# A change to a kernel

A Trainium2 kernel in raw Bass. Each change is traced through the code before it is run; then its result is given, and at the end why.

## The inputs

From the reference program:

~~~python
kernel_name = 'mk_early_fusion_d1_tok_img768_r4_ad33c6'
~~~

The reference program's inputs, by name, type and shape:

~~~text
x: float32 [4, 3, 64, 64]
txt: float32 [4, 128, 192]
L0_tok_W0: float32 [64, 48]
L0_tok_b0: float32 [64]
L0_tok_W1: float32 [64, 192]
L0_tok_b1: float32 [64]
L0_tok_W2: float32 [64, 768]
L0_tok_b2: float32 [64]
L0_tok_Wf: float32 [192, 192]
L0_tok_bf: float32 [192]
L0_tok_idx0: int32 [4096]
L0_tok_idx1: int32 [1024]
L0_tok_idx2: int32 [256]
L0_attn_in_proj_w: float32 [384, 192]
L0_attn_conv_w: float32 [192, 1, 4]
L0_attn_conv_b: float32 [192]
L0_attn_dt_w: float32 [192, 192]
L0_attn_dt_b: float32 [192]
L0_attn_B_w: float32 [16, 192]
L0_attn_C_w: float32 [16, 192]
L0_attn_A_log: float32 [192, 16]
L0_attn_D_param: float32 [192]
L0_attn_out_w: float32 [192, 192]
L0_attn_ln_g: float32 [192]
L0_attn_ln_b: float32 [192]
L0_ffn_Wr: float32 [8, 192]
L0_ffn_Wi: float32 [8, 768, 192]
L0_ffn_bi: float32 [8, 768]
L0_ffn_Wo: float32 [8, 192, 768]
L0_ffn_bo: float32 [8, 192]
~~~

## The kernel

This version passes the check below. Parts that the changes do not touch are left out, as marked.

~~~python
from contextlib import ExitStack
import concourse.bass as bass
import numpy as np
from concourse import mybir
F32 = mybir.dt.float32
BF16 = mybir.dt.bfloat16
I32 = mybir.dt.int32
U32 = mybir.dt.uint32
ALU = mybir.AluOpType
ACT = mybir.ActivationFunctionType
AX_X = mybir.AxisListType.X
P = 128
NB = 4
C = 192
CB = C - P
NJ = 3
L = NJ * P
NT = NJ * NB
EMB = 64
# ... lines 20 to 23 left out
S = 16
K = 4
U = 2 * L
E = 8
# ... lines 28 to 32 left out
W_E = W_DN + FC * C + 2
# ... lines 34 to 40 left out
TOPK = 2
NTOK = NB * L
NX = 4
MT = (TOPK * NTOK + E * (P - 1)) // P
# ... lines 45 to 47 left out
C_ID = 0
C_UP = C_ID + P
C_ROW = C_UP + P
# ... lines 51 to 55 left out
C_TOK = C_IOTA + P
C_PAD = C_TOK + TOPK * NT
C_EPS = C_PAD + 1
C_LOG = C_EPS + 1
N_CST = C_LOG + len(LOG1P_PAIRS)
H_W, H_CB, H_DTB, H_D, H_A = 0, 4, 5, 6, 7
N_CH = H_A + S
def constants():
    c = np.zeros((P, N_CST), np.float32)
    c[:, C_ID:C_ID + P] = np.eye(P)
    c[:, C_UP:C_UP + P] = np.triu(np.ones((P, P)), 1)
    for pair in range(2):
        for part in range(3):
            for s in range(S):
                c[64 * pair + S * part + s, C_ROW + S * pair + s] = 1
        c[64 * pair + S:64 * pair + 3 * S, C_NEG] = -1
        c[64 * pair + 2 * S:64 * pair + 3 * S, C_NEG + 1] = -1
    c[:, C_E8:C_E8 + E] = np.arange(E)
    c[:, C_M12:C_M12 + NT] = P * np.arange(NT)
    c[:, C_MASK:C_MASK + E * NT] = (np.arange(E * NT) % NT != 0)
    c[:, C_IOTA:C_IOTA + P] = np.arange(P)
# ... lines 77 to 83 stand in the diff
def interpolation(n_in, copies):
    pos = np.clip((np.arange(N_IMG) + 0.5) * (n_in / N_IMG) - 0.5, 0, n_in - 1)
    lo = np.floor(pos).astype(int)
    hi = np.minimum(lo + 1, n_in - 1)
    m = np.zeros((n_in, N_IMG), np.float32)
    m[lo, np.arange(N_IMG)] += 1 - (pos - lo)
    m[hi, np.arange(N_IMG)] += pos - lo
    out = np.zeros((copies, n_in, copies, N_IMG), np.float32)
    for k in range(copies):
        out[k, :, k] = m
    return out.reshape(copies * n_in, copies, N_IMG)
def build(nc, d, out):
    with ExitStack() as ctx:
        def sb(name, shape, dt=F32):
            return ctx.enter_context(nc.sbuf_tensor(name, shape, dt))
        def sem(name):
            return ctx.enter_context(nc.semaphore(name))
        cst = sb("cst", [P, N_CST])
        gidx = sb("gidx", [P, G0 + G1 + G2], I32)
# ... lines 103 to 113 left out
        bo = sb("bo", [P, C])
        w_all = sb("w_all", [P, E * W_E])
        h_tok = sb("h_tok", [P, NJ, NB, C])
        xn = sb("xn", [P, NJ, NB, C])
        x_cm = sb("x_cm", [P, 6 * (L + K - 1)])
        u_cm = sb("u_cm", [P, 6 * L])
        z_cm = sb("z_cm", [P, 6 * L])
        dt_cm = sb("dt_cm", [P, 6 * L])
        dtu_cm = sb("dtu_cm", [P, 6 * L])
# ... lines 123 to 129 left out
        b_parts = sb("b_parts", [P, 2, L], BF16)
        a_neg = sb("a_neg", [P, 2, S])
        ones_sq = sb("ones_sq", [P, P])
        stats = sb("stats", [P, NB, 6])
        mv = sb("mv", [P, 3, NT, 2])
        std = sb("std", [P, 3, NT])
        rstd = sb("rstd", [P, 3, NT])
        gate = sb("gate", [P, TOPK, NT])
        gtmp = sb("gtmp", [P, 2, NT])
        tiles = sb("tiles", [P, E])
        ends = sb("ends", [P, E])
        first = sb("first", [P, E])
        logit = sb("logit", [P, NT, E])
# ... lines 143 to 149 stand in the diff
        def early(parts, n):
            nonlocal taken
            taken += n
            assert taken <= (E - LATE) * W_E
            return w_all[0:parts, taken - n:taken]
        g0 = early(P, G0 * 12).rearrange("p (d r) -> p d r", d=G0)
        g1 = early(P, G1 * 48).rearrange("p (d r) -> p d r", d=G1)
        g2 = early(P, G2 * 192).rearrange("p (d r) -> p d r", d=G2)
        r0 = early(P, 384)
        r1 = early(P, 384)
        t0 = early(48, 1024)
        t1 = early(96, 512)
        t2 = early(48, 1024)
# ... lines 163 to 172 left out
        def scan_buffer(n):
# ... lines 174 to 176 left out
            return w_all[:, late - n:late]
# ... lines 178 to 191 left out
        def table(parts, *dims):
            nonlocal used
            size = int(np.prod(dims))
# ... lines 195 to 200 left out
        idf = table(P, NT, TOPK)
        pad_at = table(P, MT)
        hot = table(P, TOPK, NT, E)
# ... lines 204 to 207 left out
        pos_k = table(P, TOPK, NT, E)
        slot_f = table(P, TOPK * NT)
        slot_i = table(P, 3, TOPK * NT).bitcast(I32)
        digit = table(P, 2, TOPK * NT)
        tcmp = table(1, MT, E)
        tex = table(1, MT)
        xf = x_cm[:, 0:NT * C].rearrange("p (t c) -> p t c", t=NT)
        x_in = dt_cm[:, 0:NX * CW].rearrange("p (n c) -> p n c", n=NX)
        xe = u_cm[:, 512:1024].rearrange("p (n c) -> p n c", n=2)
        hid = [u_cm[:, 1024:1792], z_cm[:, 0:F]]
        y_out = u_cm[:, 1792:1792 + 2 * C].rearrange("p (n c) -> p n c", n=2)
        w_now = [x_cm[:, 0:W_E], y_cm[:, 0:W_E]]
        at_lo = [z_cm[:, 0:NT * P].rearrange("p (t s) -> p t s", t=NT),
                 dtu_cm[:, 0:NT * P].rearrange("p (t s) -> p t s", t=NT)]
        at_hi = dtu_cm[:, 1536:1536 + TOPK * NT * MT].rearrange("p (k t m) -> p k t m", k=TOPK, t=NT)
# ... lines 223 to 229 stand in the diff
        u3, z3, dt3, dtu3, y3 = (q3(t[:, 0:6 * L]) for t in (u_cm, z_cm, dt_cm, dtu_cm, y_cm))
# ... lines 231 to 237 stand in the diff
        ld_tok = sem("ld_tok")
        ld_in = sem("ld_in")
        ld_mix = sem("ld_mix")
        ld_exp = sem("ld_exp")
        gath12 = sem("gath12")
        gath0 = [sem("gath0_0"), sem("gath0_1")]
        dve_set = sem("dve_set")
        rearr = sem("rearr")
        coarse_ps = sem("coarse_ps")
        coarse_sb = sem("coarse_sb")
        patch_ps = sem("patch_ps")
        patch_sb = sem("patch_sb")
        fine_ps = sem("fine_ps")
# ... lines 251 to 303 left out
        route = sem("route")
        gate_e = sem("gate_e")
        cnt_ps = sem("cnt_ps")
        tok_ps = sem("tok_ps")
        gt_ps = sem("gt_ps")
        gt_rdy = sem("gt_rdy")
        bo_ps = sem("bo_ps")
        h_final = sem("h_final")
        x_sent = sem("x_sent")
        xin_l = [sem(f"xin_l{q}") for q in range(NX)]
        xe_ps = sem("xe_ps")
        xe_rdy = sem("xe_rdy")
        up_rdy = sem("up_weights")
        dn_rdy = sem("down_weights")
        up_ps = sem("up_ps")
        hid_rdy = sem("hid_rdy")
# ... lines 320 to 335 stand in the diff
            return (t3[:, 0:NB, lo:hi].rearrange("p (b k) n -> p b k n", b=2), t3[:, NB:6, lo:hi])
        def width(n):
            return RUNS[n][1] - RUNS[n][0]
        def chunk(t3, j):
            return t3[:, :, P * j:P * j + P]
        def dt_bank(n):
            w = width(n)
            return (ps[:, 4:6, 0:2 * w].rearrange("p b (k n) -> p b k n", k=2),
                    ps[:, 3 if n < 2 else 4, 0:2 * w].rearrange("p (k n) -> p k n", k=2))
        def xt_bank(n):
            return (7, 6) if n < 2 else (4, 5)
        def bc_bank(n):
            return ps[:, 2 if n < 2 else 5, 0:2 * width(n)]
# ... lines 349 to 364 left out
        def expert_loop(eng, step):
            for i in range(NX):
                step(i, i)
            with eng.Fori(1, (MT - 2) // NX) as m:
                for q in range(NX):
                    step(m * NX + q, q)
            for i in range(NX * ((MT - 2) // NX), MT):
                step(i, i % NX)
# ... lines 373 to 384 left out
        def _(sp):
            sp.dma_start(gidx[:, :], d["gidx"]).then_inc(ld_idx, 16)
            sp.dma_start(h_tok[:, 2, :, :], d["txt"].rearrange("b p c -> p b c")).then_inc(h_ready, 16)
            sp.dma_start(cst[:, :], d["cst"]).then_inc(ld_cst, 16)
            sp.dma_start(ip_a[:, :], d["ip_a"]).then_inc(ld_in, 16)
            for half in range(2):
                sp.dma_start(ip_b[CB * half:CB * half + CB, :], d["ip_b"]).then_inc(ld_in, 16)
            for dst, src in ((chan[:, :, :], d["chan"]), (w1T, d["w1T"]), (w2T, d["w2T"]), (w0T, d["w0T"]),
                             (b12[:, :], d["b12"]), (b0[:, :], d["b0"]), (wf_hi, d["wf_hi"]), (wf_lo, d["wf_lo"]),
                             (i12[0:64, :], d["i1"][0:64, 0:N_IMG]), (i12[64:80, :], d["i2"][0:16, 0:N_IMG])):
                sp.dma_start(dst, src).then_inc(ld_tok, 16)
            sp.dma_start(dw[:, :, :], d["dw"]).then_inc(ld_tok, 16)
            for dst, src in ((bc[:, :, 0:3 * S], d["bc"][:, :, 0, 0:3 * S]), (bc[:, :, 3 * S:4 * S], d["bc"][:, :, 1, 0:S]),
                             (ow[:, :, :], d["ow"]), (wr[:, :, :], d["wr"]), (bo[:, :], d["bo"])):
                sp.dma_start(dst, src).then_inc(ld_mix, 16)
            sp.dma_start(ln_gb[:, :, :], d["ln_gb"].to_broadcast([P, 2, C])).then_inc(ld_mix, 16)
            def store_c(n):
                sp.wait_ge(bc_copied, n + 1)
                lo, hi = RUNS[n]
                for j in range(lo // P, (hi - 1) // P + 1):
                    a, b = max(lo, P * j), min(hi, P * j + P)
                    for half in range(2):
                        sp.dma_start(c_dram.rearrange("(j s) (b t) -> j s b t", j=NJ, b=NB)
# ... lines 408 to 410 left out
            def broadcast_c(at):
                r = at % RING
                if at >= RING:
                    sp.wait_ge(hc_rdy, at - RING + 1)
                sp.dma_start(c_sb[r][:, 0:4 * P], c_dram[at:at + 1, :].to_broadcast([P, 4 * P])).then_inc(c_ready[r], 16)
                for half in range(2):
                    sp.dma_start(c_sb[r][64 * half:64 * half + 64, 4 * P:6 * P],
                                 c_dram[at:at + 1, 2 * P * half:2 * P * half + 2 * P].to_broadcast([64, 2 * P]))\
                        .then_inc(c_ready[r], 16)
            def load_expert(e, piece, pieces):
                w = W_E // pieces
                at = W_E * e + w * piece
                sp.dma_start(w_all[:, at:at + w], d["w_all"][:, at:at + w]).then_inc(ld_exp, 16)
            def send_rows(j):
                sp.wait_ge(xf_rdy, j + 1)
                for c0, c1, src in ((0, C, 0), (C, CW, P)):
                    sp.dma_start(x_dram.rearrange("(b j p) c -> j p b c", b=NB, j=NJ)[j, :, :, c0:c1],
# ... lines 428 to 430 left out
            sp.wait_ge(c_stored, 16 * 4)
# ... lines 432 to 434 left out
            for at in range(RING, STEPS):
                if at == S - 3:
                    store_c(2)
                if at == S:
                    sp.wait_ge(c_stored, 16 * 8)
                broadcast_c(at)
                if at > S and at % S == 13:
                    send_rows(at // S - 1)
                if at == S:
                    sp.wait_ge(xt_ready, 6)
                if at >= S and at % 2 and piece < PIECES * (E - LATE):
                    load_expert(piece // PIECES, piece % PIECES, PIECES)
                    piece += 1
            while piece < PIECES * (E - LATE):
                load_expert(piece // PIECES, piece % PIECES, PIECES)
                piece += 1
            sp.wait_ge(summed, STEPS)
            for e in range(E - LATE, E - 1):
                load_expert(e, 0, 1)
# ... lines 454 to 469 stand in the diff
            def gather(dst, table, col, signal):
                pool.indirect_dma_start(dst, None, d[table], bass.IndirectOffsetOnAxis(
                    ap=gidx[:, col:col + 1].bitcast(U32), axis=0)).then_inc(signal, 16)
            for n in range(G2):
                gather(g2[:, n, :], "pix2", G0 + G1 + n, gath12)
            for n in range(G1):
                gather(g1[:, n, :], "pix1", G0 + n, gath12)
            for n in range(G0):
                gather(g0[:, n, :], "pix0", n, gath0[n // GROUP])
            pool.wait_ge(ld_mix, 16 * N_MIX)
            def add_shift(n):
                pool.wait_ge(xn_ready, n + 1)
                nc.gpsimd.tensor_tensor(h_tok[:, JS[n], :, :], h_tok[:, JS[n], :, :],
                                        ln_gb[:, 1:2, :].to_broadcast([P, NB, C]), ALU.add).then_inc(hb_rdy, 1)
# ... lines 484 to 498 left out
            for k in range(TOPK):
                nc.gpsimd.tensor_tensor(what[:, k, :, 0, :], at_hi[:, k, :, :],
                                        cst[:, C_TOK + NT * k:C_TOK + NT * (k + 1)].rearrange("p (t o) -> p t o", o=1)
                                        .to_broadcast([P, NT, MT]), ALU.mult)
                nc.gpsimd.tensor_tensor(what[:, k, :, 1, :], at_hi[:, k, :, :],
                                        gate[:, k, :].rearrange("p (t o) -> p t o", o=1).to_broadcast([P, NT, MT]),
                                        ALU.mult).then_inc(whats, 1)
            pool.wait_ge(route, ROUTE_TOKENS)
            pool.wait_ge(x_sent, 16 * 2 * NJ)
            def fetch(i):
                pool.indirect_dma_start(x_in[:, i % NX, :], None, x_dram, bass.IndirectOffsetOnAxis(
                    ap=tok_in[:, i:i + 1].bitcast(U32), axis=0)).then_inc(xin_l[i % NX], 16)
            for i in range(NX):
                fetch(i)
            for i in range(MT):
                if i + NX < MT:
                    pool.wait_ge(xe_ps, i + 1)
                    fetch(i + NX)
# ... lines 517 to 531 stand in the diff
                pe.wait_ge(rearr, 1)
                for b in range(NB):
                    mm = nc.tensor.transpose(ps[0:96, 0, P * b:P * b + P], r1[:, 96 * b:96 * b + 96], ident)
                mm.then_inc(coarse_ps, 1)
                for n in range(G2):
                    for b in range(NB):
                        mm = nc.tensor.transpose(ps[0:48, 1 + n, P * b:P * b + P], g2[:, n, 48 * b:48 * b + 48], ident)
                mm.then_inc(coarse_ps, 1)
            def coarse_levels():
                pe.wait_ge(ld_tok, 16 * N_TOK)
                pe.wait_ge(coarse_sb, 3)
                for kh in range(2):
                    nc.tensor.matmul(ps[0:EMB, 0, 0:256], w1T[:, kh, :], t1[:, 256 * kh:256 * kh + 256],
                                     start=(kh == 0), stop=(kh == 1))
                for k in range(GROUP):
                    mm = nc.tensor.matmul(ps[EMB:2 * EMB, 1, 0:64], w2T[:, k, :], t2[:, 64 * k:64 * k + 64],
                                          start=(k == 0), stop=(k == GROUP - 1))
                mm.then_inc(coarse_ps, 1)
            def coarse_rows():
                pe.wait_ge(coarse_sb, 5)
                pe.wait_ge(z_ready, 1)
                for b in range(NB):
                    o = ps[:, 6 + b // 2, C * (b % 2):C * (b % 2) + C]
                    nc.tensor.matmul(o[0:64, :], y12t[0:64, 64 * b:64 * b + 64], wf_hi[0:64, :], start=True, stop=True)
                    mm = nc.tensor.matmul(o[64:80, :], y12t[64:128, 16 * b:16 * b + 16], wf_hi[64:128, :],
                                          start=True, stop=True)
                mm.then_inc(coarse_ps, 1)
            def patch_transposes(jt):
# ... lines 560 to 563 left out
                for b in range(NB):
                    mm = nc.tensor.transpose(ps[0:48, patch_bank(jt)[0], P * b:P * b + P],
                                             r0[:, 48 * (NB * jt + b):48 * (NB * jt + b) + 48], ident)
                mm.then_inc(patch_ps, 1)
# ... lines 568 to 583 left out
            def fused_tokens(jt):
                pe.wait_ge(fine_sb, jt + 1)
                for b in range(NB):
                    mm = nc.tensor.matmul(ps[:, patch_bank(jt)[2] + b // 2, C * (b % 2):C * (b % 2) + C],
                                          ycat_lo[:, P * b:P * b + P], wf_lo, start=False, stop=True, skip_group_check=True)
                mm.then_inc(fused_ps, 1)
            def norm_transposes(n):
# ... lines 591 to 598 left out
                for i in range(2):
                    for pair in range(2):
                        hb = CB * pair
                        mm = nc.tensor.matmul(ps[hb:hb + CB, b64, P * i:P * i + P], xn[:, j, 2 * pair + i, P:C], ident,
                                              start=True, stop=True)
                mm.then_inc(xt_ps, 1)
            def project(xz, bank, n):
# ... lines 606 to 619 left out
                for pair in range(2):
                    hb = CB * pair
                    mm = nc.tensor.matmul(out_high[pair], ip_b[hb:hb + CB, high], xt_b[hb:hb + CB, :],
                                          start=False, stop=True, skip_group_check=True)
                return mm
# ... lines 625 to 636 left out
            def dt_low(n):
# ... lines 638 to 641 left out
                for pair in range(2):
                    hb = 64 * pair
                    mm = nc.tensor.matmul(o[pair], dw[hb:hb + 64, 1, 0:P], u_rows(pair, n)[1],
                                          start=False, stop=True, skip_group_check=True)
                mm.then_inc(dt_ps, 1)
            def dt_high_and_bc(n):
# ... lines 648 to 659 left out
                for k in range(2):
                    for pair in range(2):
                        hb = 64 * pair
                        mm = nc.tensor.matmul(two(ps[hb:hb + 64, bank[k], 0:2 * width(n)]), w[k][1][hb:hb + 64],
                                              u_rows(pair, n)[1], start=False, stop=True, skip_group_check=True)
                    mm.then_inc(dt_ps if k == 0 else bc_ps, 1)
            def keep_warm(n, bank):
                for _ in range(n):
                    nc.tensor.matmul(ps[:, bank, 0:256], ident, cst[:, 0:256], start=True, stop=True)
            pe.wait_ge(ld_cst, 16)
            keep_warm(WARM["input weights"], 0)
# ... lines 671 to 675 left out
            keep_warm(WARM["coarse levels"], 4)
# ... lines 677 to 682 left out
            keep_warm(WARM["fine patches"], 0)
# ... lines 684 to 687 left out
            keep_warm(WARM["normed rows"], 0)
# ... lines 689 to 691 left out
            keep_warm(WARM["convolution"], 0)
# ... lines 693 to 734 left out
            def out_projection(j, i):
# ... lines 736 to 740 left out
                for b in (i, 2 + i):
                    hb = 64 * (b // 2)
                    mm = nc.tensor.matmul(attn_rows(b), y3[hb:hb + 64, 4 + i, P * j:P * j + P], ow[hb:hb + 64, 1, :],
                                          start=False, stop=True, skip_group_check=True)
                if i == 1:
                    mm.then_inc(attn_ps, 1)
            def router_transposes(j):
# ... lines 748 to 750 left out
                for i in range(2):
                    for pair in range(2):
                        hb = CB * pair
                        mm = nc.tensor.matmul(ps[hb:hb + CB, 5, P * i:P * i + P], xf[:, NB * j + 2 * pair + i, P:C], ident,
                                              start=True, stop=True)
                mm.then_inc(xft_ps, 1)
            def router_logits(j, i):
# ... lines 758 to 763 left out
                for pair in range(2):
                    hb = 64 * pair
                    mm = nc.tensor.matmul(o[pair], xft_b[hb:hb + 64, P * i:P * i + P], wr[hb:hb + 64, 1, :],
                                          start=False, stop=True)
                if i == 1:
                    mm.then_inc(logit_ps, 1)
            def filler():
                nc.tensor.matmul(ps[:, 7, 256:512], ident, cst[:, 0:256], start=False, stop=True, skip_group_check=True)
            pe.wait_ge(dve_set, 6)
            skip_term(0)
            for _ in range(WARM["first step"]):
# ... lines 775 to 812 left out
                    elif s not in (2, 4):
                        filler()
                if at >= 2 and (n == 0 or s != 2):
                    sum_states(at - 2)
            sum_states(STEPS - 2)
            residual_rows(2)
            sum_states(STEPS - 1)
            for i in range(2):
                out_projection(2, i)
            keep_warm(WARM["router's rows"], 0)
            router_transposes(2)
            for i in range(2):
                router_logits(2, i)
# ... lines 826 to 840 stand in the diff
                for t in range(NT):
                    mm = nc.tensor.matmul(ps[:, 7, 0:2 * MT], at_lo[k][:, t, :],
# ... lines 843 to 849 stand in the diff
                if is_at_least(i, 2):
                    pe.wait_ge(xe_rdy, i - 1)
                for c in range(2):
                    mm = nc.tensor.transpose(ps[:, p, P * c:P * c + P], x_in[:, q, P * c:P * c + P], ident)
                mm.then_inc(xe_ps, 1)
            def up(i, p):
                pe.wait_ge(xe_rdy, i + 1)
                pe.wait_ge(up_rdy, i + 1)
                if is_at_least(i, 2):
                    pe.wait_ge(hid_rdy, i - 1)
                w = w_now[p]
                for f in range(FC):
                    nc.tensor.matmul(ps[:, 2 + 2 * p + f // 3, P * (f % 3):P * (f % 3) + P],
                                     w[:, W_UA + P * f:W_UA + P * f + P], xe[:, p, 0:P],
                                     start=(f % 3 == 0), stop=False, skip_group_check=True)
                for f in range(FC // 2):
                    for half in range(2):
                        r = slice(CB * half, CB * half + CB)
                        mm = nc.tensor.matmul(ps[:, 2 + 2 * p + half, P * f:P * f + P],
                                              w[r, W_UB + P * f:W_UB + P * f + P], xe[r, p, P:2 * P],
                                              start=False, stop=True, skip_group_check=True)
                mm.then_inc(up_ps, 1)
            def down(i, p):
                pe.wait_ge(hid_rdy, i + 1)
                pe.wait_ge(dn_rdy, i + 1)
                if is_at_least(i, 2):
                    pe.wait_ge(y_rdy, i - 1)
                for f in range(FC):
                    mm = nc.tensor.matmul(ps[:, 6 + p, 0:C], hid[p][:, P * f:P * f + P],
                                          w_now[p][:, W_DN + C * f:W_DN + C * f + C], start=(f == 0), stop=(f == FC - 1))
                mm.then_inc(down_ps, 1)
            x_transposed(0, 0)
            x_transposed(1, 1)
            up(0, 0)
            def expert_tile(i, q):
                p = q % 2
                if is_below(i, MT - 2):
                    x_transposed(i + 2, (q + 2) % NX)
                if is_below(i, MT - 1):
# ... lines 889 to 907 stand in the diff
                act.wait_ge(gath12, 16 * (G2 + G1))
                nc.scalar.activation(r1.rearrange("p (b d c) -> p d b c", b=NB, d=G1),
                                     g1.rearrange("p d (b c) -> p d b c", b=NB), ACT.Copy).then_inc(rearr, 1)
            def load_table(func):
                nc.scalar.activation(warm_act[:, :], cst[:, C_EPS:C_EPS + 1], func)
            def coarse_transposed():
                act.wait_ge(coarse_ps, 1)
                nc.scalar.activation(t1.rearrange("p (k b t) -> p b k t", k=2, b=NB),
                                     ps[0:96, 0, :].rearrange("p (b k t) -> p b k t", b=NB, k=2), ACT.Copy)\
                    .then_inc(coarse_sb, 1)
                act.wait_ge(coarse_ps, 2)
                for n in range(G2):
                    nc.scalar.activation(t2[:, 512 * n:512 * n + 512].rearrange("p (k b t) -> p b k t", k=8, b=NB),
# ... lines 921 to 947 left out
            def fused_tokens(jt):
                act.wait_ge(fused_ps, jt + 1)
                o = patch_bank(jt)[2]
                nc.scalar.activation(h_tok[:, jt, :, :].rearrange("p (h b) c -> p h (b c)", h=2), ps[:, o:o + 2, 0:2 * C],
                                     ACT.Copy).then_inc(fused_sb, 1)
            def deviation(n):
# ... lines 954 to 956 left out
                nc.scalar.activation(std[:, norm, t], mv[:, norm, t, 1], ACT.Sqrt, bias=cst[:, C_EPS:C_EPS + 1])\
# ... lines 958 to 992 left out
            def squares_of(n, start=0, stop=len(LOG1P_PAIRS)):
# ... lines 994 to 996 left out
                for i in range(start, stop):
                    nc.scalar.activation(packed(squares[i], n, 6), dt3[:, :, RUNS[n][0]:RUNS[n][1]], ACT.Square,
                                         bias=cst[:, C_LOG + i:C_LOG + i + 1]).then_inc(square_rdy, 1)
# ... lines 1000 to 1018 left out
            for g in range(2):
                ins = nc.scalar.activation(diag[:, g, :], ident, ACT.Copy, scale=chan[:, g, H_D:H_D + 1])
            ins.then_inc(diag_rdy, 1)
# ... lines 1022 to 1120 left out
            nc.scalar.activation(gate_t, ps[:, 7, 0:NJ * P], ACT.Copy).then_inc(gt_rdy, 1)
            nc.scalar.activation(std[:, 0, 0:1], std[:, 0, 1:2], ACT.Gelu)
            def hidden(i, p):
# ... lines 1124 to 1126 left out
                for f in range(FC):
                    ins = nc.scalar.activation(hid[p][:, P * f:P * f + P],
                                               ps[:, 2 + 2 * p + f // 3, P * (f % 3):P * (f % 3) + P],
                                               ACT.Gelu, bias=w_now[p][:, W_BI + f:W_BI + f + 1])
                ins.then_inc(hid_rdy, 1)
            act.wait_ge(route, ROUTE_SCALES)
            hidden(0, 0)
            def expert_tile(i, q):
                p = q % 2
                if is_below(i, MT - 1):
                    hidden(i + 1, 1 - p)
                act.wait_ge(down_ps, i + 1)
                if is_at_least(i, 2):
                    act.wait_ge(y_sent, 16 * (i - 1))
                nc.scalar.activation(y_out[:, p, :], ps[:, 6 + p, 0:C], ACT.Copy,
                                     scale=gate_s[:, bass.ds(i, 1)]).then_inc(y_rdy, 1)
            expert_loop(act, expert_tile)
        @block.vector
        def _(dve):
# ... lines 1146 to 1149 left out
            def scan_constants():
                rows = cst[:, C_ROW:C_ROW + 2 * S].rearrange("p (u s) -> p u s", u=2)
                v.tensor_copy(pick[:, 0:2, :, :].rearrange("p u s c -> p (u s) c"),
                              cst[:, C_ROW:C_ROW + 2 * S].rearrange("p (n o) -> p n o", o=1)
                              .to_broadcast([P, 2 * S, P])).then_inc(dve_set, 1)
                for half in range(2):
                    v.tensor_copy(pick[:, 2, :, 64 * half:64 * half + 64],
                                  rows[:, half, :].rearrange("p (s o) -> p s o", o=1).to_broadcast([P, S, 64]))\
                        .then_inc(dve_set, 1)
                v.memset(ones_sq[:, :], 1.0).then_inc(dve_set, 1)
                for r in range(RING):
                    ins = v.memset(segments(decay[:, r, :])[:, :, 0:2], 0.0)
                ins.then_inc(dve_set, 1)
            groups = 0
            inverses = 0
            def means(src):
                nonlocal groups
                norm, j = NORMS[groups]
                for b in range(NB):
                    ins = v.bn_stats(stats[:, b, :], src[b])
                ins.then_inc(ln_step, 1)
                groups += 1
                dve.wait_ge(ln_step, groups)
                for b in range(NB):
                    ins = v.bn_aggr(mv[:, norm, NB * j + b, :], stats[:, b, :])
                ins.then_inc(mean_rdy, 1)
# ... lines 1176 to 1186 left out
            def input_means(n):
# ... lines 1188 to 1191 left out
                means([h_tok[:, JS[n], b, :] for b in range(NB)])
            def input_norm(n):
                j = JS[n]
                inverse()
                for b in range(NB):
                    ins = normalise(0, xn[:, j, b, :], h_tok[:, j, b, :], NB * j + b)
                ins.then_inc(xn_ready, 1)
            def linear(n):
                for g in range(2):
                    dve.wait_ge(abs_rdy, 2 * n + g + 1)
                    v.tensor_scalar(run_of(dtu3, n)[g], dt_bank(n)[g], chan[:, g, H_DTB:H_DTB + 1], 0.0,
                                    ALU.add, ALU.max).then_inc(linear_rdy, 1)
            def convolution(n):
                dve.wait_ge(x_out, n + 1)
                lo, hi = RUNS[n]
                for g, q in ((0, slice(0, NB)), (1, slice(NB, 6))):
# ... lines 1208 to 1211 left out
                    for k in range(K - 1):
                        dve.wait_ge(conv_step, at + k + 1)
                        v.scalar_tensor_tensor(y, x3[:, q, lo + k:hi + k], chan[:, g, H_W + k:H_W + k + 1], y,
                                               ALU.mult, ALU.add).then_inc(conv_step, 1)
            def split(n):
                lo, hi = RUNS[n]
                part = b_parts[:, :, lo:hi]
                rows, low = packed(bc_rows, n, 2), packed(rest, n, 2)
                dve.wait_ge(bc_copied, n + 1)
                v.tensor_copy(part, rows).then_inc(split_step, 1)
                dve.wait_ge(split_step, 5 * n + 1)
                v.scalar_tensor_tensor(low, part, cst[:, C_NEG:C_NEG + 1], rows, ALU.mult, ALU.add).then_inc(split_step, 1)
# ... lines 1224 to 1226 left out
                v.scalar_tensor_tensor(low, part, cst[:, C_NEG + 1:C_NEG + 2], low, ALU.mult, ALU.add)\
# ... lines 1228 to 1230 left out
            def softplus(n):
                lo, hi = RUNS[n]
                e, poly, dtu = dt3[:, :, lo:hi], y3[:, :, lo:hi], dtu3[:, :, lo:hi]
                for i, (_, b) in enumerate(LOG1P_PAIRS):
# ... lines 1235 to 1237 left out
                    v.scalar_tensor_tensor(poly, packed(squares[i], n, 6), b, e if i == 0 else poly,
                                           ALU.add, ALU.mult).then_inc(log_step, 1)
                dve.wait_ge(log_step, 4 * n + 4)
                dve.wait_ge(linear_rdy, 2 * n + 2)
                v.scalar_tensor_tensor(e, poly, LOG1P_SCALE, dtu, ALU.mult, ALU.add).then_inc(dt_rdy, 1)
# ... lines 1243 to 1260 left out
            for p in range(2):
                ins = v.memset(segments(wide(p))[:, :, 0:2], 0.0)
            ins.then_inc(lead_set, 1)
            softplus(1)
            def state_step(at):
# ... lines 1266 to 1276 left out
                v.tensor_tensor_scan(states[p], decay[:, at % RING, :], wide(p), 0.0, ALU.mult, ALU.add).then_inc(scanned, 1)
# ... lines 1278 to 1280 left out
            def residual(j):
# ... lines 1282 to 1284 left out
                for b in range(NB):
                    t = NB * j + b
                    ins = v.scalar_tensor_tensor(rr[:, b, :], both[b], mv[:, 1, t, 0:1], ln_gb[:, 0, :],
                                                 ALU.subtract, ALU.mult)
                ins.then_inc(rr_rdy, 1)
                dve.wait_ge(rr_rdy, j + 1)
            def new_h(j):
                inverse()
                for b in range(NB):
                    t = NB * j + b
                    ins = v.scalar_tensor_tensor(h_tok[:, j, b, :], rr[:, b, :], rstd[:, 1, t:t + 1], h_tok[:, j, b, :],
                                                 ALU.mult, ALU.add)
                ins.then_inc(h_new, 1)
                dve.wait_ge(h_new, j + 1)
                means([h_tok[:, j, b, :] for b in range(NB)])
            def router_rows(j):
                inverse()
                for b in range(NB):
                    ins = normalise(2, xf[:, NB * j + b, :], h_tok[:, j, b, :], NB * j + b)
                ins.then_inc(xf_rdy, 1)
            def largest(j):
                dve.wait_ge(logit_rdy, j + 1)
                for t in range(NB * j, NB * j + NB):
                    ins = v.max(top_v[:, t, :], logit[:, t, :])
                ins.then_inc(top_step, 1)
                dve.wait_ge(top_step, 2 * j + 1)
                for t in range(NB * j, NB * j + NB):
                    ins = v.max_index(top_i[:, t, :], top_v[:, t, :], logit[:, t, :])
                ins.then_inc(top_step, 1)
            for at in range(STEPS):
# ... lines 1315 to 1327 left out
                else:
# ... lines 1329 to 1332 left out
                    elif s == 8:
                        if n == 1:
                            dve.wait_ge(hb_rdy, NJ)
# ... lines 1336 to 1346 left out
            dve.wait_ge(top_step, 2 * NJ)
            at_r = 0
            def rt(ins):
                nonlocal at_r
                at_r += 1
                ins.then_inc(route, 1)
                dve.wait_ge(route, at_r)
            rt(v.tensor_copy(idf[:, :, :], top_i[:, :, 0:TOPK]))
            e8 = cst[:, C_E8:C_E8 + E].rearrange("p (o e) -> p o e", o=1).to_broadcast([P, NT, E])
            for k in range(TOPK):
                ins = v.tensor_tensor(hot[:, k, :, :], idf[:, :, k:k + 1].to_broadcast([P, NT, E]), e8, ALU.is_equal)
            rt(ins)
            rt(v.tensor_tensor(cnt[:, :, :].rearrange("p e t -> p t e"), hot[:, 0, :, :], hot[:, 1, :, :], ALU.add))
            rt(v.tensor_tensor(gtmp[:, 0, :], top_v[:, :, 1], top_v[:, :, 0], ALU.subtract))
            assert at_r == ROUTE_EXP
            dve.wait_ge(gate_e, 1)
            rt(v.tensor_scalar(gtmp[:, 1, :], gtmp[:, 0, :], 1.0, None, ALU.add))
            rt(v.reciprocal(gate[:, 0, :], gtmp[:, 1, :]))
            rt(v.tensor_tensor(gate[:, 1, :], gtmp[:, 0, :], gate[:, 0, :], ALU.mult))
            for k in range(TOPK):
                ins = v.tensor_tensor(pos_k[:, k, :, :], hot[:, k, :, :],
                                      gate[:, k, :].rearrange("p (t o) -> p t o", o=1).to_broadcast([P, NT, E]), ALU.mult)
            rt(ins)
            dve.wait_ge(dve_set, 8)
            rt(v.tensor_tensor(gate_e8[:, :, 0:E], pos_k[:, 0, :, :], pos_k[:, 1, :, :], ALU.add))
            assert at_r == ROUTE_GATE, at_r
            dve.wait_ge(cnt_ps, 1)
            tot = ps[:, 6, 0:E * NT]
            runf = run[:, :, :].rearrange("p e t -> p (e t)")
            rt(v.tensor_tensor_scan(runf, cst[:, C_MASK:C_MASK + E * NT], tot, 0.0, ALU.mult, ALU.add))
            m12 = cst[:, C_M12:C_M12 + NT].rearrange("p (o m) -> p o m", o=1).to_broadcast([P, E, NT])
            rt(v.tensor_tensor(cmp12[:, :, :], run[:, :, NT - 1:NT].to_broadcast([P, E, NT]), m12, ALU.is_gt))
            rt(v.tensor_reduce(tiles[:, :], cmp12[:, :, :], AX_X, ALU.add))
# ... lines 1380 to 1386 stand in the diff
            for k in range(TOPK):
                ins = v.tensor_tensor(pos_k[:, k, :, :], hot[:, k, :, :], pos[:, :, :], ALU.mult)
            rt(ins)
            rt(v.tensor_reduce(slot_f, pos_k[:, :, :, :].rearrange("p k t e -> p (k t) e"), AX_X, ALU.add))
            rt(v.tensor_copy(slot_i[:, 0, :], slot_f))
            rt(v.tensor_scalar(slot_i[:, 1, :], slot_i[:, 0, :], 7, None, ALU.logical_shift_right))
            rt(v.tensor_scalar(slot_i[:, 2, :], slot_i[:, 0, :], P - 1, None, ALU.bitwise_and))
            rt(v.tensor_copy(digit[:, :, :], slot_i[:, 1:3, :]))
            dig = digit[:, :, :].rearrange("p d (k t o) -> p d k t o", k=TOPK, o=1)
            iota_m = cst[:, C_IOTA:C_IOTA + MT].rearrange("p (o m) -> p o m", o=1).to_broadcast([P, NT, MT])
            iota_p = cst[:, C_IOTA:C_IOTA + P].rearrange("p (o m) -> p o m", o=1).to_broadcast([P, NT, P])
            for k in range(TOPK):
                ins = v.tensor_tensor(at_hi[:, k, :, :], dig[:, 0, k, :, :].to_broadcast([P, NT, MT]), iota_m, ALU.is_equal)
            rt(ins)
            assert at_r == ROUTE_HI, at_r
            for k in range(TOPK):
                rt(v.tensor_tensor(at_lo[k], dig[:, 1, k, :, :].to_broadcast([P, NT, P]), iota_p, ALU.is_equal))
            t31 = cst[0:P, C_IOTA:C_IOTA + MT].rearrange("p (m o) -> p m o", o=1)[0:1].to_broadcast([1, MT, E])
            rt(v.tensor_tensor(tcmp[:, :, :], ends[0:1, :].rearrange("p (o e) -> p o e", o=1).to_broadcast([1, MT, E]),
                               t31, ALU.is_le))
# ... lines 1407 to 1417 stand in the diff
                e = dve.value_load(texi[0:1, bass.ds(i, 1)], min_val=0, max_val=E - 1)
                if is_at_least(i, 2):
                    dve.wait_ge(hid_rdy, i - 1)
                v.tensor_copy(w_now[p][:, 0:W_DN], w_all[:, bass.ds(e * W_E, W_DN)]).then_inc(up_rdy, 1)
                return e
            def down_weights(i, p, e):
                if is_at_least(i, 2):
                    dve.wait_ge(down_ps, i - 1)
                v.tensor_copy(w_now[p][:, W_DN:W_E], w_all[:, bass.ds(e * W_E + W_DN, W_E - W_DN)]).then_inc(dn_rdy, 1)
            def tokens(i, p):
                dve.wait_ge(xe_ps, i + 1)
                if is_at_least(i, 2):
                    dve.wait_ge(up_ps, i - 1)
                v.tensor_copy(xe[:, p, :], ps[:, p, 0:2 * P]).then_inc(xe_rdy, 1)
            dve.wait_ge(ld_exp, 16 * (PIECES * (E - LATE) + LATE))
            dve.wait_ge(x_sent, 16 * 2 * NJ)
            e = up_weights(0, 0)
            tokens(0, 0)
            down_weights(0, 0, e)
            def expert_tile(i, q):
                p = q % 2
                if is_below(i, MT - 1):
                    tokens(i + 1, 1 - p)
# ... lines 1441 to 1463 stand in the diff
    from concourse import mybir as _mybir
    from concourse.bass_utils import run_bass_kernel_spmd as _run
    a = {n: _np.asarray(v) for n, v in x.items()}
    cat = _np.concatenate
    def patches(p):
        h = 64 // p
        t = a["x"].reshape(4, 3, h, p, h, p).transpose(2, 4, 0, 3, 5, 1)
        return t.reshape(h * h, 4 * p * p * 3)
    def chunks(w):
        return _np.stack([w[0:128], cat([w[128:192], w[128:192]])], axis=1)
    def parts(w):
        return cat([w.T, w.T, w.T, _np.zeros_like(w.T)], axis=1)
# ... lines 1476 to 1478 left out
    d = {
        "pix0": patches(1), "pix1": patches(2), "pix2": patches(4),
        "gidx": cat([a[T + "idx0"].reshape(2, 128, 16).transpose(1, 0, 2).reshape(128, 32),
                     a[T + "idx1"].reshape(64, 2, 8).transpose(1, 0, 2).reshape(128, 8),
                     a[T + "idx2"].reshape(16, 2, 8).transpose(2, 0, 1).reshape(128, 2)], axis=1),
        "txt": a["txt"], "cst": constants(),
# ... lines 1485 to 1489 left out
        "chan": chunks(cat([a[A + "conv_w"].reshape(192, 4), a[A + "conv_b"][:, None], a[A + "dt_b"][:, None],
                            a[A + "D_param"][:, None], a[A + "A_log"]], axis=1)),
        "ip_a": a[A + "in_proj_w"].T[0:128], "ip_b": a[A + "in_proj_w"].T[128:192],
        "dw": chunks(a[A + "dt_w"].T),
        "bc": chunks(_np.stack([parts(a[A + "B_w"]), parts(a[A + "C_w"])], axis=1)),
        "ow": chunks(a[A + "out_w"].T), "wr": chunks(a[M + "Wr"].T),
        "ln_gb": _np.stack([a[A + "ln_g"], a[A + "ln_b"]])[None],
        "w_all": cat([
# ... lines 1498 to 1501 left out
            _np.zeros((128, 8, 2), _np.float32)], axis=2).reshape(128, -1),
        "bo": cat([cat([a[M + "bo"], _np.zeros((24, 192), _np.float32)])] * 4),
# ... lines 1504 to 1506 left out
    for name, v in d.items():
        v = _np.ascontiguousarray(v)
        arrays["in_" + name] = v
        args[name] = nc.dram_tensor("in_" + name, v.shape, _mybir.dt.from_np(v.dtype), kind="ExternalInput").ap()
    out = nc.dram_tensor("out_0", (4, 384, 192), F32, kind="ExternalOutput").ap()
# ... lines 1512 to 1514 left out
~~~

## The check

Each version is built for the chip and then run in the instruction-level simulator with its race detector on. The run must end, and the outputs must be finite and agree with the reference within bounds. A version can fail by a data race, a semaphore race, a deadlock, NaN or inf, wrong values, a read of memory that it has not written, or a refusal by the build. The simulator fills memory that was never written with NaN and refuses most reads of bytes that still belong to an earlier tile. The race detector takes semaphore waits and drains, with what follows from them, as order. Queue order serves between TensorE's matmuls and transposes, except in the row-tile case below; on another engine it does not order a compute instruction's write after an earlier compute instruction's read, whatever the distance. It also counts as data races, when nothing orders them, two engines on one PSUM bank and 32-partition quadrant, reads included; two matmuls from different row tiles of one tiling mode into one bank and quadrant; and two Pool instructions in which different Q7 cores both read or both write the same 16 partitions, the cores being counted from each operand's start partition. A wait on an engine's compute instruction covers its earlier compute instructions. Most reads of SBUF or PSUM bytes last written under another tensor's name are refused, padding included.

## Change 1, to the kernel above

~~~diff
--- before.py
+++ after.py
@@ -77,7 +77,7 @@
     j, b = np.divmod(np.arange(NT), NB)
     for k in range(TOPK):
         c[:, C_TOK + NT * k:C_TOK + NT * (k + 1)] = TOPK * (np.arange(P)[:, None] + L * b + P * j) + k + 1
-    c[:, C_PAD] = TOPK * NTOK + np.arange(P) + 1
+    c[:, C_PAD] = TOPK * (NTOK + np.arange(P)) + 1
     c[:, C_EPS] = EPS
     c[:, C_LOG:] = [a for a, _ in LOG1P_PAIRS]
     return c
@@ -143,7 +143,7 @@
         top_v = sb("top_v", [P, NT, 8])
         top_i = sb("top_i", [P, NT, 8], U32)
         tok_in = sb("tok_in", [P, MT], I32)
-        tok_out = sb("tok_out", [P, MT], I32)
+        tok_row = sb("tok_row", [P, MT], I32)
         gate_s = sb("gate_s", [P, MT])
         texi = sb("texi", [1, MT], I32)
         taken = 0
@@ -223,7 +223,6 @@
         what = u_cm[:, 0:TOPK * NT * 2 * MT].rearrange("p (k t w m) -> p k t w m", k=TOPK, t=NT, w=2)
         gate_e8 = z_cm[:, 1536:1920].rearrange("p (t e) -> p t e", t=NT)
         gate_t = z_cm[:, 1920:2304]
-        y_two = w_all[:, 0:NT * TOPK * C].rearrange("p (t k c) -> p t k c", t=NT, k=TOPK)
         ps = ctx.enter_context(nc.psum_tensor("ps", [P, 8, 512], F32))
         def q3(t):
             return t.rearrange("p (q n) -> p q n", q=6)
@@ -231,7 +230,7 @@
         x3 = q3(x_cm[:, :])
         ident = cst[:, C_ID:C_ID + P]
         x_dram = nc.dram_tensor("x_dram", [NTOK, CW], F32, kind="Internal").ap()
-        y_dram = nc.dram_tensor("y_dram", [TOPK * NTOK + P, C], F32, kind="Internal").ap()
+        sum_dram = nc.dram_tensor("sum_dram", [NTOK + P, C], F32, kind="Internal").ap()
         c_dram = nc.dram_tensor("c_dram", [NJ * S, NB * P], F32, kind="Internal").ap()
         ld_idx = sem("ld_idx")
         ld_cst = sem("ld_cst")
@@ -320,16 +319,14 @@
         down_ps = sem("down_ps")
         y_rdy = sem("y_rdy")
         y_sent = sem("y_sent")
-        y_back = [sem(f"y_back{j}") for j in range(NJ)]
-        summed_up = sem("summed_up")
-        summed_pool = sem("summed_pool")
+        sum_set = sem("sum_set")
         out_st = sem("out_st")
         N_TOK, N_IN, N_MIX = 11, 3, 6
         JS = [2, 0, 1]
         RUNS = [(2 * P + K - 1, L), (0, P), (P, 2 * P + K - 1)]
         NORMS = [(0, 2), (0, 0), (0, 1), (1, 0), (2, 0), (1, 1), (2, 1), (1, 2), (2, 2)]
         WARM = {"input weights": 10, "coarse levels": 2, "fine patches": 16, "normed rows": 8, "convolution": 8,
-                "first step": 12, "router's rows": 14, "counts": 6, "slots": 10, "first tile": 6}
+                "first step": 12, "router's rows": 14, "counts": 6, "slots": 4, "first tile": 6}
         STEPS = NJ * S
         def run_of(t3, n):
             lo, hi = RUNS[n]
@@ -454,16 +451,14 @@
             send_rows(2)
             sp.wait_ge(logit_ps, NJ)
             load_expert(E - 1, 0, 1)
+            sp.wait_ge(h_final, 1)
+            for j in range(NJ):
+                sp.dma_start(sum_dram[0:NTOK, :].rearrange("(b j p) c -> j p b c", b=NB, j=NJ)[j], h_tok[:, j, :, :])\
+                    .then_inc(sum_set, 16)
             sp.wait_ge(y_sent, 16 * MT)
-            y_rows = y_dram[0:TOPK * NTOK, :].rearrange("(b j p k) c -> j p b (k c)", b=NB, j=NJ, k=TOPK)
-            for j in range(NJ):
-                sp.dma_start(y_two[:, NB * j:NB * j + NB, :, :].rearrange("p b k c -> p b (k c)"), y_rows[j])\
-                    .then_inc(y_back[j], 16)
-            for j in range(NJ):
-                sp.wait_ge(summed_up, TOPK * (j + 1))
-                sp.wait_ge(summed_pool, TOPK * (j + 1))
-                sp.dma_start(out.rearrange("b (j p) c -> j p b c", j=NJ)[j], h_tok[:, j, :, :]).then_inc(out_st, 16)
-            sp.wait_ge(out_st, 16 * NJ)
+            for b in range(NB):
+                sp.dma_start(out[b], sum_dram[L * b:L * b + L, :]).then_inc(out_st, 16)
+            sp.wait_ge(out_st, 16 * NB)
         @block.gpsimd
         def _(pool):
             pool.wait_ge(ld_idx, 16)
@@ -517,15 +512,11 @@
                 pool.wait_ge(y_rdy, i + 1)
                 if i:
                     pool.wait_ge(y_sent, 16 * i)
-                pool.indirect_dma_start(y_dram, bass.IndirectOffsetOnAxis(
-                    ap=tok_out[:, i:i + 1].bitcast(U32), axis=0), y_out[:, i % 2, :], None).then_inc(y_sent, 16)
-            pool.wait_ge(h_final, 1)
-            for j in range(NJ):
-                pool.wait_ge(y_back[j], 16)
-                for k in range(TOPK):
-                    nc.gpsimd.tensor_tensor(h_tok[:, j, NB - 1, :], h_tok[:, j, NB - 1, :],
-                                            y_two[:, NB * j + NB - 1, k, :], ALU.add).then_inc(summed_pool, 1)
-                    pool.wait_ge(summed_pool, TOPK * j + k + 1)
+                else:
+                    pool.wait_ge(sum_set, 16 * NJ)
+                pool.indirect_dma_start(sum_dram, bass.IndirectOffsetOnAxis(
+                    ap=tok_row[:, i:i + 1].bitcast(U32), axis=0), y_out[:, i % 2, :], None,
+                    compute_op=ALU.add).then_inc(y_sent, 16)
         @block.tensor
         def _(pe):
             def coarse_transposes():
@@ -826,15 +817,26 @@
             keep_warm(WARM["counts"], 0)
             pe.wait_ge(route, ROUTE_CNT)
             cv = cnt[:, :, :].rearrange("p e t -> p (e t)")
-            nc.tensor.matmul(ps[:, 1, 0:E * NT], cst[:, C_UP:C_UP + P], cv, start=True, stop=True)
+            nc.tensor.matmul(ps[:, 6, 128:128 + E * NT], cst[:, C_UP:C_UP + P], cv, start=True, stop=True)
             nc.tensor.matmul(ps[:, 6, 0:E * NT], ones_sq[:, :], cv, start=True, stop=True).then_inc(cnt_ps, 1)
             pe.wait_ge(route, ROUTE_GATE)
             for j in range(NJ):
                 mm = nc.tensor.transpose(ps[:, 7, P * j:P * j + P],
                                          gate_e8[:, NB * j:NB * j + NB, :].rearrange("p t e -> p (t e)"), ident)
             mm.then_inc(gt_ps, 1)
-            keep_warm(WARM["slots"], 0)
             pe.wait_ge(gt_rdy, 1)
+            for b in range(NB):
+                for j in range(2):
+                    mm = nc.tensor.matmul(ps[:, b, 256 * j:256 * j + C], gate_t[32 * b:32 * b + E, P * j:P * j + P],
+                                          bo[32 * b:32 * b + E, :], start=True, stop=True)
+            mm.then_inc(bo_ps, 1)
+            for b in range(NB):
+                if b >= 2:
+                    pe.wait_ge(bo_ps, b)
+                nc.tensor.matmul(ps[:, 4 + b % 2, 256 * (b // 2):256 * (b // 2) + C],
+                                 gate_t[32 * b:32 * b + E, 2 * P:3 * P], bo[32 * b:32 * b + E, :],
+                                 start=True, stop=True).then_inc(bo_ps, 1)
+            keep_warm(WARM["slots"], 7)
             for k in range(TOPK):
                 pe.wait_ge(route, ROUTE_LO + k)
                 pe.wait_ge(whats, k + 1)
@@ -843,7 +845,8 @@
                                           what[:, k, t, :, :].rearrange("p w m -> p (w m)"),
                                           start=(k == 0 and t == 0), stop=(k == TOPK - 1 and t == NT - 1))
             mm.then_inc(tok_ps, 1)
-            keep_warm(WARM["first tile"], 2)
+            keep_warm(WARM["first tile"], 6)
+            pe.wait_ge(h_final, 1)
             def x_transposed(i, q):
                 p = q % 2
                 pe.wait_ge(xin_l[q], 16 * (i // NX + 1) if isinstance(i, int) else (i - q) * (16 // NX) + 16)
@@ -889,19 +892,6 @@
                     up(i + 1, 1 - p)
                 down(i, p)
             expert_loop(pe, expert_tile)
-            pe.wait_ge(xe_rdy, MT)
-            pe.wait_ge(hid_rdy, MT)
-            for b in range(NB):
-                for j in range(2):
-                    mm = nc.tensor.matmul(ps[:, b, 256 * j:256 * j + C], gate_t[32 * b:32 * b + E, P * j:P * j + P],
-                                          bo[32 * b:32 * b + E, :], start=True, stop=True)
-            mm.then_inc(bo_ps, 1)
-            for b in range(NB):
-                if b >= 2:
-                    pe.wait_ge(bo_ps, b)
-                nc.tensor.matmul(ps[:, 4 + b % 2, 256 * (b // 2):256 * (b // 2) + C],
-                                 gate_t[32 * b:32 * b + E, 2 * P:3 * P], bo[32 * b:32 * b + E, :],
-                                 start=True, stop=True).then_inc(bo_ps, 1)
         @block.scalar
         def _(act):
             def coarse_order():
@@ -1380,7 +1370,7 @@
             rt(v.tensor_tensor_scan(ends[:, :], ones_sq[:, 0:E], tiles[:, :], 0.0, ALU.mult, ALU.add))
             rt(v.tensor_tensor(first[:, :], ends[:, :], tiles[:, :], ALU.subtract))
             rt(v.tensor_tensor(runf, runf, tot, ALU.subtract))
-            rt(v.tensor_tensor(runf, runf, ps[:, 1, 0:E * NT], ALU.add))
+            rt(v.tensor_tensor(runf, runf, ps[:, 6, 128:128 + E * NT], ALU.add))
             rt(v.scalar_tensor_tensor(pos[:, :, :].rearrange("p t e -> p e t"),
                                       first[:, :].rearrange("p (e o) -> p e o", o=1).to_broadcast([P, E, NT]),
                                       float(P), run[:, :, :], ALU.mult, ALU.add))
@@ -1407,11 +1397,20 @@
             rt(v.tensor_reduce(tex[:, :], tcmp[:, :, :], AX_X, ALU.add))
             rt(v.tensor_scalar(tex[:, :], tex[:, :], float(E - 1), None, ALU.min))
             rt(v.tensor_copy(texi[:, :], tex[:, :]))
+            dve.wait_ge(bo_ps, 1)
+            for b in range(NB):
+                v.tensor_tensor(h_tok[:, 0:2, b, :], h_tok[:, 0:2, b, :],
+                                ps[:, b, :].rearrange("p (j c) -> p j c", j=2)[:, :, 0:C], ALU.add)
+            dve.wait_ge(bo_ps, 1 + NB)
+            for h in range(2):
+                ins = v.tensor_tensor(h_tok[:, 2, 2 * h:2 * h + 2, :], h_tok[:, 2, 2 * h:2 * h + 2, :],
+                                      ps[:, 4:6, 256 * h:256 * h + C], ALU.add)
+            ins.then_inc(h_final, 1)
             dve.wait_ge(tok_ps, 1)
             rt(v.tensor_scalar(pad_at, ps[:, 7, 0:MT], 0.0, cst[:, C_PAD:C_PAD + 1], ALU.is_equal, ALU.mult))
-            rt(v.scalar_tensor_tensor(tok_out[:, :], ps[:, 7, 0:MT], -1.0, pad_at, ALU.add, ALU.add))
-            rt(v.tensor_scalar(tok_in[:, :], tok_out[:, :], 1, None, ALU.logical_shift_right))
-            rt(v.tensor_scalar(tok_in[:, :], tok_in[:, :], NTOK - 1, None, ALU.min))
+            rt(v.scalar_tensor_tensor(tok_row[:, :], ps[:, 7, 0:MT], -1.0, pad_at, ALU.add, ALU.add))
+            rt(v.tensor_scalar(tok_row[:, :], tok_row[:, :], 1, None, ALU.logical_shift_right))
+            rt(v.tensor_scalar(tok_in[:, :], tok_row[:, :], NTOK - 1, None, ALU.min))
             rt(v.tensor_copy(gate_s[:, :], ps[:, 7, MT:2 * MT]))
             assert at_r == ROUTE_SCALES, at_r
             def up_weights(i, p):
@@ -1441,23 +1440,6 @@
                     e = up_weights(i + 1, 1 - p)
                     down_weights(i + 1, 1 - p, e)
             expert_loop(dve, expert_tile)
-            dve.wait_ge(bo_ps, 1)
-            for b in range(NB):
-                v.tensor_tensor(h_tok[:, 0:2, b, :], h_tok[:, 0:2, b, :],
-                                ps[:, b, :].rearrange("p (j c) -> p j c", j=2)[:, :, 0:C], ALU.add)
-            dve.wait_ge(bo_ps, 1 + NB)
-            for h in range(2):
-                ins = v.tensor_tensor(h_tok[:, 2, 2 * h:2 * h + 2, :], h_tok[:, 2, 2 * h:2 * h + 2, :],
-                                      ps[:, 4:6, 256 * h:256 * h + C], ALU.add)
-            ins.then_inc(h_final, 1)
-            dve.wait_ge(h_final, 1)
-            for j in range(NJ):
-                dve.wait_ge(y_back[j], 16)
-                for k in range(TOPK):
-                    v.tensor_tensor(h_tok[:, j, 0:NB - 1, :], h_tok[:, j, 0:NB - 1, :],
-                                    y_two[:, NB * j:NB * j + NB - 1, k, :],
-                                    ALU.add).then_inc(summed_up, 1)
-                    dve.wait_ge(summed_up, TOPK * j + k + 1)
 def kernel(**x):
     import numpy as _np
     import concourse.bacc as _bacc
~~~

### Trace

1. The diff, hunk by hunk.
- `C_PAD` becomes `TOPK * (NTOK + p) + 1`.
- `tok_out` becomes `tok_row`, same shape and dtype. `y_two` goes.
- `y_dram` [3072+128, C] becomes `sum_dram` [1536+128, C].
- `y_back`, `summed_up` and `summed_pool` go; `sum_set` arrives. `WARM["slots"]` goes from 10 to 4.
- SP: after `h_final`, three DMAs write `h_tok` to `sum_dram[0:NTOK]`; after `y_sent`, four DRAM-to-DRAM DMAs fill `out`.
- Pool: the scatter becomes an accumulate-add into `sum_dram`; the tail adds go.
- PE: the count prefix moves from bank 1 to bank 6 columns 128:224; the `bo` matmuls move before the slot matmuls; warm-ups use banks 7 and 6; a wait on `h_final` precedes `x_transposed`.
- DVE: reads the prefix from bank 6, does the `bo` adds before `tok_ps`, and computes `tok_row` and `tok_in`.

2. Index arithmetic. A real slot holds `TOPK * tok + k + 1`. Subtracting 1 and shifting right by 1 gives `tok`, for k = 0 and for k = 1. An empty slot holds 0, so `pad_at` is 2*(1536+p)+1; minus 1 is 2*(1536+p), and shifted it is 1536+p. For p = 127 that is 1663, the last row of `sum_dram`. `tok_in` is clamped to 1535, inside `x_dram`. The number of `rt` calls after `tok_ps` stays five, so `ROUTE_SCALES` still holds.

3. Do indices repeat inside one scatter? The Trainium skill's DMA page says that duplicated destinations in one accumulating DMA lose addends. A tile of 128 slots belongs to one expert, and a token picks an expert at most once, so real rows are distinct. Pad rows differ by p. No duplicate exists within a DMA.

4. Order between scatters. For i = 0 Pool waits `sum_set` >= 48, the total of all three initial stores. For i = 1 it waits `y_sent` >= 16, for i = 15 >= 240, for i = 30 >= 480. Each accumulate starts after the previous one has landed. SP waits `y_sent` >= 496 before the output copies. Both edges rest on full completion counts.

5. Count matmuls in bank 6. Both are single full-row matmuls with `start=True`, in columns 128:224 and 0:96. The second clears bits over the bank but not data, and no later matmul accumulates on the first. `cnt_ps` sits on the second, and PE completes in order. DVE's reads of bank 6 come before `ROUTE_HI`. `keep_warm(WARM["first tile"], 6)` comes after PE has waited `ROUTE_LO + 1`, hence after those reads.

6. Bank 7. The gate transposes fill it, ACT reads it with `.then_inc(gt_rdy, 1)`, and PE waits `gt_rdy` before the new warm-ups there. The slot matmuls then begin with `start=(k == 0 and t == 0)`, overwriting the warm-up values. DVE reads after `tok_ps`, and the following warm-up is in bank 6. No collision.

7. `bo` matmuls. Row tile b writes bank b for b = 0..3, one row tile per bank. In the second loop b = 0 uses bank 4 and b = 1 bank 5; b = 2 waits `bo_ps` >= 2, which is b = 0 done, and b = 3 waits >= 3. DVE reads banks 0 to 3 after `bo_ps` >= 1 while PE is in banks 4, 5, 7 or 6. It reads 4:6 after `bo_ps` >= 5. For h, i the bank is 4+i and the column 256*h, matching b = 2h+i. PE rewrites banks 0 to 5 only after `pe.wait_ge(h_final, 1)`.

8. Is there a cycle of waits? PE needs `gt_rdy`, then `ROUTE_LO` and `whats`; DVE supplies the route values before it waits on `bo_ps`. DVE finishes `h_final` before waiting on `tok_ps`, and PE increments `tok_ps` before waiting on `h_final`. SP has issued the last expert load before its wait on `h_final`. Pool's first scatter needs `sum_set`, which follows `h_final`. No cycle closes.

9. `h_tok`. DVE's adds touch disjoint slices, and their earlier same-engine readers are covered by `rt` waits. SP reads after `h_final`, whose increment on the last add covers the earlier ones. The printed lines hold no later writer. `gate_t` is `z_cm[:, 1920:2304]`, beyond `at_lo[0]` at 0:1536 and `gate_e8` at 1536:1920, so the slot work leaves it intact.

10. Shapes. `sum_dram[...]` rearranged at j is [128, 4, 192], like `h_tok[:, j]`; its row is 384*b + 128*j + p, the same formula as `C_TOK`. `out[b]` and `sum_dram[L*b:L*b+L]` are both [384, 192]. Accumulation from the GpSimd queue is legal by the DMA page, and the dtype is F32 on both sides.

11. Who writes each row of `sum_dram` before the accumulate reads it? The DMA page says that an accumulate reads its destination and writes it later. The only plain writers are the three SP stores, with destination `sum_dram[0:NTOK, :]`, rows 0 to 1535. Rows 1536 to 1663 have no writer before the scatters. The tensor is `kind="Internal"`, so no input fills it.

12. Are those rows really touched? MT = (3072 + 8*127)//128 = 31, so there are 31*128 = 3968 slots for 3072 assignments, and 896 slots are pads for any routing. By step 2 each pad goes to row 1536+p. The first tile holding one makes the accumulate read a row never written, whose fill is NaN. The addend is finite with gate 0, so NaN + 0 stays NaN in the row, and later pads with that p read it again.

13. Does the NaN reach `out`? The output copies read rows up to 384*3+383 = 1535 only, so the values of `out` are unharmed. Previously the pad scatter was a plain write that read nothing, so this read is new. The check names a read of memory not written as a failure even where the value is unused. Whether the simulator tests the destination of an accumulate is not visible in the code.

14. Weighing. Order, banks, indices and waits all close. The one open fault is the read-modify-write of rows 1536 to 1663 without initialisation; it occurs on every schedule, since pads always exist. It should show as a read of unwritten memory, or else as NaN along the way. A pass remains possible if accumulate destinations go unchecked. The forecast is a failure on the unwritten read.

Verdict before the run: it reads memory that it has not written, or goes out of bounds (chance of passing: 42 in 100).

### Result

The version passed the check. It also gave the right result on a Trainium2 chip.

## Why change 1 passed

A near version failed with a data race:

~~~text
PsumBankConflict: PSUM bank conflict (core 0): DVE READ(ps) and the earlier PE WRITE(ps) both use PSUM bank 7, partitions 0-31, and nothing orders them: the earlier instruction is PE instruction #689 and engine DVE is only synchronized with PE instructions through #683.
Prior Instruction I-1822 :  PE Matmult out=[dt.float32@ps_set+3584:[[4096, 128], [1, 256]]] in=[dt.float32@cst_set:[[564, 128], [1, 256]], dt.float32@cst_set:[[564, 128], [1, 128]]] start_tensor_calc=True stop_tensor_calc=True tile_size=(128, 128) tile_position=(0, 0) 
[cut]
~~~

From that version to this one:

~~~diff
--- before.py
+++ after.py
@@ -846,5 +846,5 @@
                                           start=(k == 0 and t == 0), stop=(k == TOPK - 1 and t == NT - 1))
             mm.then_inc(tok_ps, 1)
-            keep_warm(WARM["first tile"], 7)
+            keep_warm(WARM["first tile"], 6)
             pe.wait_ge(h_final, 1)
             def x_transposed(i, q):
~~~

The easiest place to break is bank 7 just after the slot matmuls. PE ends them with `mm.then_inc(tok_ps, 1)` and runs six warm-up matmuls at once. DVE, after `dve.wait_ge(tok_ps, 1)`, reads `ps[:, 7, 0:MT]` and `ps[:, 7, MT:2 * MT]`. Nothing orders those reads against the warm-ups.

The near version had `keep_warm(WARM["first tile"], 7)`. Its message shows a PE write at `ps_set+3584`, which is 7*512, 256 columns wide, with DVE synchronized only through #683. Likely #683 is the last slot matmul and #689 the sixth warm-up; the DVE instruction is not named. Two engines on one bank and quadrant is the rule, from the message and the Trainium skill's PSUM page.

`keep_warm(WARM["first tile"], 6)` avoids it. DVE's bank 6 reads (`tot` and the moved prefix) precede `ROUTE_LO`, which PE has awaited. The old bank 2 would meet DVE's `bo` reads of `ps[:, b, :]`, since the warm-up stands before `pe.wait_ge(h_final, 1)` (not run).

The new sum holds because each scatter waits for the previous one's full `y_sent` count, the first waits `16 * NJ` on `sum_set`, and rows within one scatter are distinct. Pad slots add only into rows 1536 to 1663, which `sum_dram[L * b:L * b + L, :]` never copies to `out`.

The trace in hindsight. Steps 11 to 14 led to the wrong verdict. The facts in 11 and 12 stand: no plain write reaches rows 1536 to 1663, and 31*128 - 3072 = 896 pad slots go there. Step 12 then took the destination's NaN fill as what the accumulate meets, and step 14 turned that into a likely failure, although step 13 had said that the simulator's treatment of an accumulate's destination is not visible. The passing run shows that this access was not refused, nor was any NaN there reported; it does not show how the simulator handles it.

The printed code already showed that the rows cannot matter to the result: `out[b]` is filled from rows 0 to 1535 only, which step 13 itself worked out, and the printed code reads `sum_dram` nowhere else, apart from the accumulates' own reads of their destination rows. The right output on the chip agrees with that. The unwritten rows are in the passing version.

Steps 5 and 6 closed the real risk correctly, bank 6 against bank 7 after `tok_ps`. The other counts, 48, 496 and 1663, hold on recount.

To carry over. When filler matmuls follow the increment that releases another engine's PSUM read, check that their bank is neither the one being read nor one with reads still pending. When an accumulating scatter sends padding to scratch rows of a float32 DRAM tensor, as here, trace whether any later read takes those rows before counting their missing initialisation as a fault.
